# A change to a kernel

A Trainium2 kernel in raw Bass. Each change is traced through the code before it is run; then its result is given, and at the end why.

## The inputs

From the reference program:

~~~python
kernel_name = 'mk_perceiver_d1_seqx_r4_5c07e9'
~~~

The reference program's inputs, by name, type and shape:

~~~text
x: float32 [16, 64, 256]
ctx_1024: float32 [16, 256, 256]
L0_xattn_Wq: float32 [256, 256]
L0_xattn_Wk: float32 [256, 256]
L0_xattn_Wv: float32 [256, 256]
L0_attn_Wq: float32 [256, 256]
L0_attn_Wk: float32 [256, 256]
L0_attn_Wv: float32 [256, 256]
L0_attn_g_scale: float32 []
L0_ffn_gate_w: float32 [8, 256]
L0_ffn_lb_bias: float32 [8]
L0_ffn_expert_gate_w: float32 [8, 128, 256]
L0_ffn_expert_up_w: float32 [8, 128, 256]
L0_ffn_expert_down_w: float32 [8, 256, 128]
L0_ffn_shared_gate_w: float32 [256, 256]
L0_ffn_shared_up_w: float32 [256, 256]
L0_ffn_shared_down_w: float32 [256, 256]
~~~

## The kernel

This version passes the check below. Parts that the changes do not touch are left out, as marked.

~~~python
from contextlib import ExitStack
import concourse.bass as bass
from concourse import mybir
ALU = mybir.AluOpType
ACT = mybir.ActivationFunctionType
AX = mybir.AxisListType
F32 = mybir.dt.float32
F32R = mybir.dt.float32r
F16 = mybir.dt.float16
P = 128
D = 256
KC = D // P
BATCH = 16
SEQ = 64
CTX = 256
TOK = BATCH * SEQ
TILES = TOK // P
GB = P // SEQ
GK = GB * CTX
XH = 4
XD = D // XH
XP = XH // 2
SH = 16
SD = D // SH
SP_ = SH // 2
NE = 8
CH = 128
SHARED = 2
# ... lines 29 to 34 stand in the diff
XSCALE = float(XD) ** -0.5
LOG_LIFT = 2.0 ** 20
# ... lines 37 to 42 stand in the diff
            return ctx.enter_context(nc.sbuf_tensor(name, shape, dt))
        def sem(name):
# ... lines 45 to 47 left out
        rank_sb = sb("rank_sb", [P, TILES, NE])
        ones = sb("ones", [P, P])
        minus_half = sb("minus_half", [P, 2 * SH])
# ... lines 51 to 54 left out
        bias_neg = sb("bias_neg", [NE, 1])
        gate_raw = sb("gate_raw", [P, KC, NE])
        gate_hl = [sb(f"gate_{n}", [P, KC, P], F32R) for n in ("hi", "lo")]
        xs = sb("xs", [P, TILES, D])
        wx_raw = sb("wx_raw", [P, 3, KC, D])
        wx = [sb(f"wx_{n}", [P, 3, KC, D], F32R) for n in ("hi", "lo")]
        ws_raw = sb("ws_raw", [P, KC, 3 * D])
# ... lines 62 to 69 left out
        lnt = [sb(f"lnt_{n}", [P, KC, TOK], F32R) for n in ("hi", "lo")]
        ln2t = [sb(f"ln2t_{n}", [P, KC, P], F32R) for n in ("hi", "lo")]
        ctx_raw = [sb(f"ctx_raw{n}", [P, KC, GK]) for n in range(2)]
        cx = [sb(f"cx_{n}", [P, 2, KC, GK], F32R) for n in ("hi", "lo")]
        qbd = [sb(f"qbd_{n}", [P, XP, BATCH, P], F32R) for n in ("hi", "lo")]
# ... lines 75 to 82 left out
        raw = sb("raw", [P, 2 * D])
        sq = sb("sq", [P, 2 * D])
# ... lines 85 to 95 left out
        s32 = sb("s32", [P, GB, SP_, SEQ])
        sh = [sb(f"s_{n}", [P, GB, SP_, SEQ], F16) for n in ("hi", "lo")]
        rsum2 = sb("rsum2", [P, TILES, SH])
        att2 = sb("att2", [P, D])
        et = sb("et", [NE, TOK])
# ... lines 101 to 108 left out
        tally = sb("tally", [P, TILES, 2, NE])
        total = sb("total", [P, 2 * NE])
        cnt = sb("cnt", [P, NE])
        rcnt = sb("rcnt", [P, NE])
        wmean = sb("wmean", [P, NE])
        coef = sb("coef", [P, TILES, NE])
        wf_raw = [wx_raw[:, :, :, :].rearrange("p a c n -> p (a c n)")[:, n * WC:(n + 1) * WC] for n in range(2)]
        wf_own = [sb(f"wf_{n}", [P, 2, WC], F32R) for n in ("hi", "lo")]
# ... lines 117 to 124 stand in the diff
            return ps[:, b, :]
        d_const = sem("d_const")
        d_x = [sem(f"d_x{n}") for n in range(2)]
        d_wx = [sem(f"d_wx{n}") for n in range(3)]
        d_ws = sem("d_ws")
        d_ctx = [sem(f"d_ctx{n}") for n in range(2)]
# ... lines 131 to 137 left out
        cx_hi, cx_lo = sem("cx_hi"), sem("cx_lo")
        wf_hi, wf_lo = sem("wf_hi"), sem("wf_lo")
        p_lo, s_lo, p_hi, s_hi = sem("p_lo"), sem("s_lo"), sem("p_hi"), sem("s_hi")
# ... lines 141 to 143 left out
        s_done, ss_done = sem("s_done"), sem("ss_done")
        k_done, v_done = sem("k_done"), sem("v_done")
        ln2_turned, ln3_turned = sem("ln2_turned"), sem("ln3_turned")
        p_turned, pv_done, spv_done = sem("p_turned"), sem("pv_done"), sem("spv_done")
        qkv_done = sem("qkv_done")
        q_turned, k_turned = sem("q_turned"), sem("k_turned")
        logits_done, e_turned, tally_done = sem("logits_done"), sem("e_turned"), sem("tally_done")
        gate_done, up_done, down_done = sem("gate_done"), sem("up_done"), sem("down_done")
# ... lines 152 to 155 left out
        raw_ready, sq_ready, sv_hi = sem("raw_ready"), sem("sq_ready"), sem("sv_hi")
        log_ready, guess_ready = sem("log_ready"), sem("guess_ready")
        kbd_ready, et_ready = sem("kbd_ready"), sem("et_ready")
        sg_ready, h_hi = sem("sg_ready"), sem("h_hi")
        const_ready = sem("const_ready")
# ... lines 161 to 165 left out
        unit_ready, stack_hi, stack_ready = sem("unit_ready"), sem("stack_hi"), sem("stack_ready")
        ln2_lo, ln3_lo = sem("ln2_lo"), sem("ln3_lo")
        k_lo, v_lo, sv_lo = sem("k_lo"), sem("v_lo"), sem("sv_lo")
        ss_sum, ss_ready = sem("ss_sum"), sem("ss_ready")
        rsum_ready, att_ready, x_cross = sem("rsum_ready"), sem("att_ready"), sem("x_cross")
        rsum2_ready, att2_ready, x_self = sem("rsum2_ready"), sem("att2_ready"), sem("x_self")
        qt_ready = sem("qt_ready")
        route = sem("route")
        tally_ready, coef_ready = sem("tally_ready"), sem("coef_ready")
        h_ready, h_lo, x_ffn = sem("h_ready"), sem("h_lo"), sem("x_ffn")
        SLOTS = TILES + 5
        def tile_of(slot, lag):
            g = slot - lag
            return g if 0 <= g < TILES else None
        block = ctx.enter_context(nc.Block())
        @block.sync
        def _(sp):
            sp.dma_start(wx_raw[:, 1], w_cross[:, 1]).then_inc(d_wx[1], 16)
            sp.dma_start(ctx_raw[0][:, :, :], ctx_t[0]).then_inc(d_ctx[0], 16)
            for n in range(2):
                h = TILES // 2
                sp.dma_start(xs[:, n * h:(n + 1) * h, :],
                             x.rearrange("(t p) d -> p t d", p=P)[:, n * h:(n + 1) * h, :]).then_inc(d_x[n], 16)
            for n in (2, 0):
                sp.dma_start(wx_raw[:, n], w_cross[:, n]).then_inc(d_wx[n], 16)
# ... lines 191 to 210 stand in the diff
        @block.gpsimd
        def _(pool):
            def split_hi(dst, src):
                return pool.tensor_scalar(dst, src, 1.0, 0.0, ALU.mult, ALU.add)
            def inverse_std(n, g0, g1, stats_done):
                pool.wait_ge(ln_stats[n], stats_done)
                pool.tensor_scalar(veps[n][:, g0:g1], meanvar[n][:, g0:g1, 1], 1.0, EPS_LN, ALU.mult, ALU.add
# ... lines 218 to 223 left out
            def context_hi(g):
                pool.wait_ge(d_ctx[g % 2], 16 * (g // 2 + 1))
                if g >= 2:
                    pool.wait_ge(v_done, (GK // P) * (g - 1))
                split_hi(cx[0][:, g % 2], ctx_raw[g % 2][:, :, :]).then_inc(cx_hi, 1)
            def context_lo(g):
                pool.wait_ge(cx_hi, g + 1)
                pool.tensor_tensor(cx[1][:, g % 2], ctx_raw[g % 2][:, :, :], cx[0][:, g % 2].bitcast(F32),
# ... lines 232 to 242 stand in the diff
            inverse_std(0, 0, TILES // 2, TILES // 2)
            inverse_std(0, TILES // 2, TILES, TILES)
# ... lines 245 to 248 left out
            for n in range(2):
                pool.memset(gate_hl[n][:, :, :].bitcast(F32), 0.0).then_inc(zeroed, 1)
# ... lines 251 to 260 left out
            for i in range(SLOTS):
                g = tile_of(i, 1)
                if g is not None:
                    for b in range(GB):
# ... lines 265 to 267 left out
                        pool.tensor_tensor(ph[1][:, b], p32[:, b], ph[0][:, b], ALU.subtract).then_inc(p_lo, 1)
                g = tile_of(i, 4)
                if g is not None:
                    for b in range(GB):
                        pool.wait_ge(s_hi, GB * g + b + 1)
                        if g >= 1:
                            pool.wait_ge(spv_done, g)
                        pool.tensor_tensor(sh[1][:, b], s32[:, b], sh[0][:, b], ALU.subtract).then_inc(s_lo, 1)
# ... lines 276 to 281 stand in the diff
                    if g >= 2:
                        pool.wait_ge(unit_ready, g - 1)
                    pool.wait_ge(guess_ready, g + 1)
                    pool.tensor_tensor(newton[:, :], guess[:, :], guess[:, :], ALU.mult).then_inc(newton_step, 1)
                    pool.wait_ge(newton_step, 3 * g + 1)
                    pool.tensor_tensor(newton[:, :], newton[:, :], ssm[:, :], ALU.mult).then_inc(newton_step, 1)
                    pool.wait_ge(newton_step, 3 * g + 2)
                    pool.tensor_scalar(newton[:, :], newton[:, :], -0.5, 1.5, ALU.mult, ALU.add
                                       ).then_inc(newton_step, 1)
                    pool.wait_ge(newton_step, 3 * g + 3)
                    pool.tensor_tensor(rnorm[:, g % 2, :], newton[:, :], guess[:, :], ALU.mult
                                       ).then_inc(rnorm_ready, 1)
                g = tile_of(i, 4)
                if g is not None:
                    inverse_std(2, g, g + 1, g + 1)
# ... lines 297 to 305 stand in the diff
            def keys_hi(g):
                for m in range(XP):
                    act.wait_ge(k_done, XP * g + m + 1)
                    act.copy(kt[0][:, m, :], bank(m)).then_inc(k_hi, 1)
            def values_hi(g):
                for n in range(2):
# ... lines 312 to 317 stand in the diff
                act.copy(wx[0][:, n], wx_raw[:, n]).then_inc(wx_hi, 1)
            keys_hi(0)
            values_hi(0)
            for n in range(TILES // 2):
                act.wait_ge(ln1_turned, 2 * (n + 1))
                act.copy(lnt[0][:, :, n * 2 * P:(n + 1) * 2 * P].rearrange("p c (t m) -> p t c m", t=2),
                         bank(4 + n).rearrange("p (t c m) -> p t c m", t=2, c=KC)).then_inc(ln1_hi, 1)
            act.wait_ge(zeroed, 1)
            act.wait_ge(const_ready, 3)
# ... lines 327 to 334 left out
            for i in range(SLOTS):
                g = tile_of(i, 1)
                if g is not None:
                    for b in range(GB):
                        act.wait_ge(negmax_ready, GB * g + b + 1)
                        if g >= 1:
                            act.wait_ge(p_lo, GB * (g - 1) + b + 1)
                        for m in range(XP):
                            ins = act.activation(p32[:, b, m], bank(4 + b)[:, m * CTX:(m + 1) * CTX], ACT.Exp,
                                                 bias=negmax[:, g, b, m:m + 1])
# ... lines 345 to 350 stand in the diff
                        act.wait_ge(ss_done, GB * g + b + 1)
                        if g >= 1:
# ... lines 353 to 358 stand in the diff
                if g3 is not None:
                    act.wait_ge(ln3_turned, g3 + 1)
                if g2 is not None:
                    act.wait_ge(ln2_turned, g2 + 1)
                    act.copy(ln2t[0][:, :, :], bank(6)[:, D:2 * D].rearrange("p (c m) -> p c m", c=KC)
# ... lines 364 to 384 left out
                if g is not None:
# ... lines 386 to 394 left out
                    for b in range(GB):
                        for j in range(2):
                            src = bank(6)[b * SEQ:(b + 1) * SEQ, 0:D].rearrange("p (a j d) -> p a j d", j=2, d=SD)
                            act.copy(vbd[0][j * SEQ:(j + 1) * SEQ, g % 3, b, :, j, 0:SD], src[:, :, j]
# ... lines 399 to 401 left out
                        act.wait_ge(rnorm_ready, g)
                    act.activation(logs[:, :], ssm[:, :], ACT.Ln, scale=LOG_LIFT).then_inc(log_ready, 1)
# ... lines 404 to 426 stand in the diff
            def layernorm_stats(n, g):
                dve.bn_stats(stats[n][:, g, :], xs[:, g, :]).then_inc(stat_ready, 1)
                count["stat"] += 1
                dve.wait_ge(stat_ready, count["stat"])
                dve.bn_aggr(meanvar[n][:, g, :], stats[n][:, g, :]).then_inc(ln_stats[n], 1)
            def normalize(n, g, dst, ready):
                dve.wait_ge(rstd_ready[n], g + 1)
                dve.wait_ge(ln_stats[n], g + 1)
                dve.tensor_scalar(dst, xs[:, g, :], meanvar[n][:, g, 0:1], rstd[n][:, g:g + 1],
                                  ALU.subtract, ALU.mult).then_inc(ready, 1)
# ... lines 437 to 445 left out
            def values_lo(g):
                for n in range(2):
                    dve.wait_ge(v_hi, 2 * g + n + 1)
                    view = (slice(None), g % 2, slice(2 * n, 2 * n + 2), slice(None), slice(0, XD))
                    dve.tensor_tensor(vx[1][view], bank(3 - n).rearrange("p (t h d) -> p t h d", t=2, h=XH),
                                      vx[0][view], ALU.subtract).then_inc(v_lo, 1)
            def context_lo(g):
                dve.wait_ge(cx_hi, g + 1)
                dve.tensor_tensor(cx[1][:, g % 2], ctx_raw[g % 2][:, :, :], cx[0][:, g % 2].bitcast(F32),
# ... lines 455 to 462 stand in the diff
                dve.wait_ge(ln1_hi, n + 1)
                cols = slice(n * 2 * P, (n + 1) * 2 * P)
                dve.tensor_tensor(lnt[1][:, :, cols].rearrange("p c (t m) -> p t c m", t=2),
                                  bank(4 + n).rearrange("p (t c m) -> p t c m", t=2, c=KC),
                                  lnt[0][:, :, cols].bitcast(F32).rearrange("p c (t m) -> p t c m", t=2),
                                  ALU.subtract).then_inc(ln1_lo, 1)
            dve.memset(minus_half[:, :], -0.5).then_inc(const_ready, 1)
            dve.memset(ones[:, :], 1.0).then_inc(const_ready, 1)
            dve.memset(qbd[0][:, :, :, :].bitcast(F32), 0.0).then_inc(const_ready, 1)
            dve.memset(half_log[:, :], HALF_LOG).then_inc(const_ready, 1)
# ... lines 473 to 512 left out
            dve.tensor_tensor(gate_hl[1][:, :, 0:NE], gate_raw[:, :, :], gate_hl[0][:, :, 0:NE].bitcast(F32),
                              ALU.subtract).then_inc(const_ready, 1)
            def add_attention(g, psum, heads, hd, rs, scaled, rs_ready, scaled_ready, x_done):
                dve.reciprocal(rs[:, g, :], psum[:, :, hd]).then_inc(rs_ready, 1)
                dve.wait_ge(rs_ready, g + 1)
                if g >= 1:
                    dve.wait_ge(x_done, g)
                dve.tensor_tensor(scaled[:, :].rearrange("p (h d) -> p h d", h=heads), psum[:, :, 0:hd],
                                  rs[:, g, :].unsqueeze(2).to_broadcast([P, heads, hd]), ALU.mult
                                  ).then_inc(scaled_ready, 1)
# ... lines 523 to 528 stand in the diff
                    for b in range(GB):
                        dve.wait_ge(s_done, GB * g + b + 1)
# ... lines 531 to 533 left out
                if g is not None:
                    dve.wait_ge(rnorm_ready, g + 1)
                    dve.wait_ge(raw_ready, g + 1)
# ... lines 537 to 562 left out
                if g is not None:
# ... lines 564 to 567 left out
                    dve.wait_ge(unit_ready, g + 1)
                    if g >= 1:
                        dve.wait_ge(k_turned, g)
                    for a in range(2):
                        dve.tensor_copy(his[a], twice[a]).then_inc(stack_hi, 1)
# ... lines 573 to 578 stand in the diff
                    if tile_of(i, 5) is not None:
                        dve.wait_ge(ln3_hi, tile_of(i, 5) + 1)
                    dve.tensor_tensor(ln2t[1][:, :, :], bank(6)[:, D:2 * D].rearrange("p (c m) -> p c m", c=KC),
                                      ln2t[0][:, :, :].bitcast(F32), ALU.subtract).then_inc(ln2_lo, 1)
# ... lines 583 to 598 left out
                if g is not None:
# ... lines 600 to 602 left out
                    dve.tensor_reduce(ss[:, :], sq[:, :].rearrange("p (h d) -> p h d", d=SD), AX.X, ALU.add
                                      ).then_inc(ss_sum, 1)
                    dve.wait_ge(ss_sum, g + 1)
# ... lines 606 to 617 stand in the diff
                    for b in range(GB):
                        for j in range(2):
                            src = bank(6)[b * SEQ:(b + 1) * SEQ, 0:D].rearrange("p (a j d) -> p a j d", j=2, d=SD)
# ... lines 621 to 634 stand in the diff
                dve.wait_ge(route, count["route"])
            def over_experts(a):
                return a[:, :].unsqueeze(2).to_broadcast([P, TILES, NE])
            def over_tiles(a):
                return a[:, :].unsqueeze(1).to_broadcast([P, TILES, NE])
            def pick_first(src, best, hot):
                step(dve.tensor_reduce(best[:, :], src[:, :, :], AX.X, ALU.max))
                step(dve.tensor_tensor(r1[:, :, :], src[:, :, :], over_experts(best), ALU.is_equal))
# ... lines 643 to 691 stand in the diff
            step(dve.tensor_scalar(cnt[:, :], total[:, NE:], 1.0, None, ALU.max))
# ... lines 693 to 704 stand in the diff
                n = 0
                for c in range(k):
                    for a, b in PARTS:
                        mm = pe.matmul(dst, lhs(a, c), rhs(b, c), start=(n == 0), stop=(n == 3 * k - 1))
                        n += 1
                return mm
            pe.wait_ge(d_const, 16 * 6)
            def keys(g):
                pe.wait_ge(cx_lo, g + 1)
                for m in range(XP):
                    product(bank(m), lambda a, c: wx[a][:, 1, c, m * P:(m + 1) * P],
                            lambda b, c: cx[b][:, g % 2, c, :], KC).then_inc(k_done, 1)
            def values(t, g):
# ... lines 718 to 723 stand in the diff
            for t in range(GK // P):
                values(t, 0)
            pe.wait_ge(d_const, 16 * 6)
            for t in range(TILES):
                pe.wait_ge(xn1_ready, t + 1)
                for c in range(KC):
                    o = ((t % 2) * KC + c) * P
# ... lines 731 to 740 left out
            for i in range(1, SLOTS):
                g = tile_of(i, 1)
                if g is not None:
# ... lines 744 to 746 left out
                    for b in range(GB):
# ... lines 748 to 751 left out
                        mm.then_inc(s_done, 1)
                g = tile_of(i, 0)
                if g is not None:
                    if tile_of(i - 1, 2) is not None:
                        pe.wait_ge(raw_ready, tile_of(i - 1, 2) + 1)
# ... lines 757 to 759 left out
                if tile_of(i - 1, 2) is not None:
# ... lines 761 to 766 stand in the diff
                    pe.wait_ge(qt_ready, g + 1)
                    for b in range(GB):
                        for a in range(SP_):
# ... lines 770 to 775 stand in the diff
                        pe.wait_ge(q_lo, 8)
                    pe.wait_ge(v_lo, 2 * g)
                    for t in range(GK // P):
                        if t == 0 and tile_of(i - 1, 4) is not None:
                            pe.wait_ge(att2_ready, tile_of(i - 1, 4) + 1)
                        if t == 2 and tile_of(i - 1, 1) is not None:
                            pe.wait_ge(att_ready, tile_of(i - 1, 1) + 1)
# ... lines 783 to 816 left out
                if g is not None:
# ... lines 818 to 820 left out
                    if g >= 1:
                        pe.wait_ge(raw_ready, g)
                    for b, lo, hi in ((0, 0, 2 * D), (6, 2 * D, 3 * D)):
                        if b == 6 and tile_of(i, 5) is not None:
# ... lines 825 to 830 stand in the diff
                    pe.wait_ge(sv_lo, 4 * (g + 1))
                    if g >= 1:
                        pe.wait_ge(att2_ready, g)
                    if i < TILES:
                        pe.wait_ge(v_lo, 2 * i + 1)
                    for b in range(GB):
                        for a in range(SP_):
                            w = 2 * (SD + 1)
                            mm = product(bank(3)[b * SEQ:(b + 1) * SEQ, a * w:(a + 1) * w],
# ... lines 840 to 845 stand in the diff
                    pe.wait_ge(v_lo, 2 * (min(i, TILES - 1) + 1))
                    if g == 0:
                        pe.wait_ge(zeroed, 3)
                    else:
                        pe.wait_ge(att_ready, g)
                    for b in range(GB):
                        for h in range(XH):
                            mm = product(bank(2)[b * SEQ:(b + 1) * SEQ, h * (XD + 1):(h + 1) * (XD + 1)],
# ... lines 854 to 899 stand in the diff
           L0_ffn_expert_down_w, L0_ffn_shared_gate_w, L0_ffn_shared_up_w, L0_ffn_shared_down_w):
# ... lines 901 to 908 left out
    ctx_t = np.asarray(ctx_1024).reshape(TILES, GB, CTX, KC, P).transpose(0, 4, 3, 1, 2).reshape(TILES, P, KC, GK)
    sg, su, sd = (np.asarray(a) for a in (L0_ffn_shared_gate_w, L0_ffn_shared_up_w, L0_ffn_shared_down_w))
# ... lines 911 to 935 left out
~~~

## The check

Each version is built for the chip and then run in the instruction-level simulator with its race detector on. The run must end, and the outputs must be finite and agree with the reference within bounds. A version can fail by a data race, a semaphore race, a deadlock, NaN or inf, wrong values, a read of memory that it has not written, or a refusal by the build. The simulator fills memory that was never written with NaN and refuses most reads of bytes that still belong to an earlier tile. The race detector takes semaphore waits and drains, with what follows from them, as order. Queue order serves between TensorE's matmuls and transposes, except in the row-tile case below; on another engine it does not order a compute instruction's write after an earlier compute instruction's read, whatever the distance. It also counts as data races, when nothing orders them, two engines on one PSUM bank and 32-partition quadrant, reads included; two matmuls from different row tiles of one tiling mode into one bank and quadrant; and two Pool instructions in which different Q7 cores both read or both write the same 16 partitions, the cores being counted from each operand's start partition. A wait on an engine's compute instruction covers its earlier compute instructions. Most reads of SBUF or PSUM bytes last written under another tensor's name are refused, padding included.

## Change 1, to the kernel above

~~~diff
--- before.py
+++ after.py
@@ -29,6 +29,7 @@
 CHUNKS = SHARED + NE
 WC = 2 * KC * CH + D
 WBUF = 4
+EARLY = WBUF
 HALF = TOK // 2
 EPS_LN = 1e-5
 EPS_NORM = 1e-12
@@ -37,6 +38,16 @@
 HALF_LOG = 6.931471805599453
 LIFT = 8.317766166719343
 PARTS = ((0, 0), (0, 1), (1, 0))
+def step_of(c, half):
+    return EARLY * half + c if c < EARLY else 2 * c + half
+STEPS = [(c, half) for half in range(2) for c in range(EARLY)] + \
+        [(c, half) for c in range(EARLY, CHUNKS) for half in range(2)]
+def gate_up_banks(k):
+    if k < EARLY:
+        return (4, 5) if k % 2 == 0 else (2, 0)
+    return (1, 3) if k % 2 == 0 else (0, 2)
+def downs_through(c):
+    return TILES * max(c, SHARED - 1)
 def build(nc, x, ctx_t, w_cross, w_self, g_scale, gate_w, lb_bias, w_ffn, ident32, ident16, rank, out):
     with ExitStack() as ctx:
         def sb(name, shape, dt=F32):
@@ -117,8 +128,8 @@
         wf = [[wf_own[n][:, 0, :], wf_own[n][:, 1, :]]
               + [cx[n][:, u].rearrange("p c k -> p (c k)")[:, 0:WC] for u in range(2)] for n in range(2)]
         sg = p32[:, :, :, :].rearrange("p b m k -> p b (m k)")
-        h32 = s32[:, :, :, :].rearrange("p b a q -> p b (a q)")
-        hh = [qbd[n][:, :, :, :].rearrange("p m b q -> p (m b q)")[:, 0:2 * TOK].rearrange("p (u t) -> p u t", u=2)
+        h32 = [sq[:, :], raw[:, :]]
+        hh = [qbd[n][:, :, :, :].rearrange("p m b q -> p (m b q)").rearrange("p (u t) -> p u t", u=WBUF)
               for n in range(2)]
         ps = ctx.enter_context(nc.psum_tensor("ps", [P, 8, 512], F32))
         def bank(b):
@@ -191,20 +202,24 @@
             for dst, src in ((id32[:, :], ident32), (id16[:, :], ident16), (rank_sb[:, :, :], rank),
                              (g_sb[:, :], g_scale), (bias_sb[:, :], lb_bias), (gate_raw[:, :, :], gate_w)):
                 sp.dma_start(dst, src).then_inc(d_const, 16)
-            for g in range(1, TILES):
-                if g == 2:
-                    sp.dma_start(ws_raw[:, :, :], w_self).then_inc(d_ws, 16)
-                if g >= 2:
-                    sp.wait_ge(cx_lo, g - 1)
-                sp.dma_start(ctx_raw[g % 2][:, :, :], ctx_t[g]).then_inc(d_ctx[g % 2], 16)
-            for c in range(CHUNKS):
+            def load_chunk(c):
                 if c == 0:
                     sp.wait_ge(wx_lo, 3)
                 if c >= 2:
                     sp.wait_ge(wf_lo, c - 1)
                 sp.dma_start(wf_raw[c % 2], w_ffn[c]).then_inc(d_wf[c % 2], 16)
+            for g in range(1, TILES):
+                if g == 2:
+                    sp.dma_start(ws_raw[:, :, :], w_self).then_inc(d_ws, 16)
+                if g in (4, 5):
+                    load_chunk(g - 4)
+                if g >= 2:
+                    sp.wait_ge(cx_lo, g - 1)
+                sp.dma_start(ctx_raw[g % 2][:, :, :], ctx_t[g]).then_inc(d_ctx[g % 2], 16)
+            for c in range(2, CHUNKS):
+                load_chunk(c)
             for n in range(TILES // 2):
-                sp.wait_ge(x_ffn, (CHUNKS - 1) * TILES + 2 * n + 2)
+                sp.wait_ge(x_ffn, downs_through(CHUNKS - 2) + 2 * n + 2)
                 sp.dma_start(out.rearrange("(t p) d -> p t d", p=P)[:, 2 * n:2 * n + 2, :],
                              xs[:, 2 * n:2 * n + 2, :]).then_inc(d_out, 16)
             sp.wait_ge(d_out, 16 * (TILES // 2))
@@ -232,11 +247,23 @@
                                    ALU.subtract).then_inc(cx_lo, 1)
             def chunk_hi(c):
                 pool.wait_ge(d_wf[c % 2], 16 * (c // 2 + 1))
-                if c >= 2:
+                if c in (2, 3):
                     pool.wait_ge(v_done, (GK // P) * TILES)
                 if c >= WBUF:
-                    pool.wait_ge(down_done, TILES * (c - WBUF + 1))
+                    pool.wait_ge(down_done, downs_through(c - WBUF))
                 split_hi(wf[0][c % WBUF], wf_raw[c % 2]).then_inc(wf_hi, 1)
+            def early_chunk(c):
+                chunk_hi(c)
+                pool.wait_ge(wf_hi, c + 1)
+                pool.tensor_tensor(wf[1][c % WBUF], wf_raw[c % 2], wf[0][c % WBUF].bitcast(F32), ALU.subtract
+                                   ).then_inc(wf_lo, 1)
+            def early_hidden_lo(k):
+                c, half = STEPS[k]
+                tokens = slice(half * HALF, (half + 1) * HALF)
+                pool.wait_ge(s_done, GB * TILES)
+                pool.wait_ge(h_hi, k + 1)
+                pool.tensor_tensor(hh[1][:, c % WBUF, tokens], h32[k % 2],
+                                   hh[0][:, c % WBUF, tokens].bitcast(F32), ALU.subtract).then_inc(h_lo, 1)
             pool.memset(qbd[1][:, :, :, :].bitcast(F32), 0.0).then_inc(zeroed, 1)
             context_hi(0)
             pool.wait_ge(const_ready, 2)
@@ -276,6 +303,11 @@
                 if 2 <= i + 1 < TILES:
                     context_hi(i + 1)
                     context_lo(i + 1)
+                if TILES - 1 <= i <= TILES + 1:
+                    early_chunk(i - (TILES - 2))
+                if i == TILES + 2:
+                    early_hidden_lo(0)
+                    early_hidden_lo(1)
                 g = tile_of(i, 2)
                 if g is not None:
                     pool.wait_ge(ss_ready, g + 1)
@@ -297,9 +329,11 @@
                 g = tile_of(i, 1)
                 if g is not None:
                     inverse_std(1, g, g + 1, g + 1)
-                if i in (SLOTS - 3, SLOTS - 2):
-                    chunk_hi(i - (SLOTS - 3))
-            for c in range(2, CHUNKS):
+                if i == TILES - 2:
+                    early_chunk(0)
+            for k in range(2, EARLY):
+                early_hidden_lo(k)
+            for c in range(EARLY, CHUNKS):
                 chunk_hi(c)
         @block.scalar
         def _(act):
@@ -312,6 +346,23 @@
                     act.wait_ge(v_done, (GK // P) * g + 2 * n + 2)
                     act.copy(vx[0][:, g % 2, 2 * n:2 * n + 2, :, 0:XD],
                              bank(3 - n).rearrange("p (t h d) -> p t h d", t=2, h=XH)).then_inc(v_hi, 1)
+            def gate_activation(k):
+                act.wait_ge(gate_done, k + 1)
+                if k == 0:
+                    act.wait_ge(p_lo, GB * TILES)
+                if k >= 2:
+                    act.wait_ge(h_ready, k - 1)
+                act.activation(sg[:, k % 2], bank(gate_up_banks(k)[0]), ACT.Silu).then_inc(sg_ready, 1)
+            def hidden_hi(k):
+                c, half = STEPS[k]
+                act.wait_ge(h_ready, k + 1)
+                if c >= WBUF:
+                    act.wait_ge(down_done, downs_through(c - WBUF))
+                act.copy(hh[0][:, c % WBUF, half * HALF:(half + 1) * HALF], h32[k % 2]).then_inc(h_hi, 1)
+            def router_exp(n):
+                act.wait_ge(logits_done, n + 1)
+                act.activation(et[:, n * HALF:(n + 1) * HALF], bank(ROUTER_BANKS[n])[0:NE, :], ACT.Exp,
+                               bias=bias_neg[:, 0:1], scale=-1.0).then_inc(et_ready, 1)
             act.preload_act_table_set("natural_log_exp_and_others")
             for n in (1, 2, 0):
                 act.wait_ge(d_wx[n], 16)
@@ -345,6 +396,9 @@
                         ins.then_inc(exp_done, 1)
                 if 1 <= i < TILES:
                     keys_hi(i)
+                if i == TILES + 2:
+                    gate_activation(0)
+                    gate_activation(1)
                 g = tile_of(i, 4)
                 if g is not None:
                     for b in range(GB):
@@ -353,6 +407,10 @@
                             act.wait_ge(s_lo, GB * (g - 1) + b + 1)
                         act.activation(s32[:, b], bank(6 + b).rearrange("p (a q) -> p a q", q=SEQ), ACT.Exp,
                                        bias=g_shift[:, 0:1], scale=g_sb[:, 0:1]).then_inc(sexp_done, 1)
+                if i == TILES + 3:
+                    router_exp(0)
+                    gate_activation(2)
+                    gate_activation(3)
                 if 1 <= i < TILES:
                     values_hi(i)
                 g2, g3 = tile_of(i, 2), tile_of(i, 5)
@@ -404,23 +462,18 @@
                     act.wait_ge(log_ready, g + 1)
                     act.activation(guess[:, :], logs[:, :], ACT.Exp, scale=-0.5, bias=half_log[:, 0:1]
                                    ).then_inc(guess_ready, 1)
-            for n in range(2):
-                act.wait_ge(logits_done, n + 1)
-                act.activation(et[:, n * HALF:(n + 1) * HALF], bank(4 + n)[0:NE, :], ACT.Exp,
-                               bias=bias_neg[:, 0:1], scale=-1.0).then_inc(et_ready, 1)
-            act.wait_ge(p_lo, GB * TILES)
-            act.wait_ge(s_done, GB * TILES)
-            for c in range(CHUNKS):
-                for n in range(2):
-                    act.wait_ge(gate_done, 2 * c + n + 1)
-                    if c >= 1:
-                        act.wait_ge(h_ready, 2 * (c - 1) + n + 1)
-                    act.activation(sg[:, n], bank(n), ACT.Silu).then_inc(sg_ready, 1)
-                for n in range(2):
-                    act.wait_ge(h_ready, 2 * c + n + 1)
-                    if c >= 2:
-                        act.wait_ge(down_done, TILES * (c - 1))
-                    act.copy(hh[0][:, c % 2, n * HALF:(n + 1) * HALF], h32[:, n]).then_inc(h_hi, 1)
+                if i == TILES + 2:
+                    hidden_hi(0)
+                    hidden_hi(1)
+                if i == TILES + 3:
+                    hidden_hi(2)
+                    hidden_hi(3)
+            router_exp(1)
+            for k in range(EARLY, len(STEPS)):
+                gate_activation(k)
+                if k > EARLY:
+                    hidden_hi(k - 1)
+            hidden_hi(len(STEPS) - 1)
         @block.vector
         def _(dve):
             count = {"stat": 0, "route": 0}
@@ -455,8 +508,8 @@
                                   ALU.subtract).then_inc(cx_lo, 1)
             def chunk_lo(c):
                 dve.wait_ge(wf_hi, c + 1)
-                if c >= WBUF:
-                    dve.wait_ge(down_done, TILES * (c - WBUF + 1))
+                dve.wait_ge(wf_lo, c)
+                dve.wait_ge(down_done, downs_through(c - WBUF))
                 dve.tensor_tensor(wf[1][c % WBUF], wf_raw[c % 2], wf[0][c % WBUF].bitcast(F32),
                                   ALU.subtract).then_inc(wf_lo, 1)
             def ln1_part(n):
@@ -523,6 +576,38 @@
                 dve.wait_ge(scaled_ready, g + 1)
                 dve.tensor_tensor(xs[:, g, :], xs[:, g, :], scaled[:, :], ALU.add).then_inc(x_done, 1)
                 dve.wait_ge(x_done, g + 1)
+            def hidden(k):
+                dve.wait_ge(sg_ready, k + 1)
+                dve.wait_ge(up_done, k + 1)
+                if k == 0:
+                    dve.wait_ge(ss_sum, TILES)
+                if k == 1:
+                    dve.wait_ge(unit_ready, TILES)
+                if k >= 2:
+                    dve.wait_ge(h_hi, k - 1)
+                    dve.wait_ge(h_lo, k - 1)
+                dve.tensor_tensor(h32[k % 2], sg[:, k % 2], bank(gate_up_banks(k)[1]), ALU.mult
+                                  ).then_inc(h_ready, 1)
+            def hidden_lo(k):
+                c, half = STEPS[k]
+                tokens = slice(half * HALF, (half + 1) * HALF)
+                dve.wait_ge(h_hi, k + 1)
+                if k == EARLY:
+                    dve.wait_ge(h_lo, k)
+                dve.tensor_tensor(hh[1][:, c % WBUF, tokens], h32[k % 2],
+                                  hh[0][:, c % WBUF, tokens].bitcast(F32), ALU.subtract).then_inc(h_lo, 1)
+            def add_shared(half):
+                for t in range(half * TILES // 2, (half + 1) * TILES // 2):
+                    dve.wait_ge(down_done, 2 * (t // 2) + 2)
+                    y = bank(4 + t % 4 // 2)[:, (t % 2) * D:(t % 2 + 1) * D]
+                    dve.tensor_tensor(xs[:, t, :], y, xs[:, t, :], ALU.add).then_inc(x_ffn, 1)
+            def add_expert(c):
+                for t in range(TILES):
+                    dve.wait_ge(down_done, downs_through(c - 1) + 2 * (t // 2) + 2)
+                    dve.wait_ge(x_ffn, downs_through(c - 2) + t + 1 if c > SHARED else t + 1)
+                    dve.scalar_tensor_tensor(out=xs[:, t, :], in0=bank(4 + t // 2)[:, (t % 2) * D:(t % 2 + 1) * D],
+                                             scalar=coef[:, t, c - SHARED:c - SHARED + 1], in1=xs[:, t, :],
+                                             op0=ALU.mult, op1=ALU.add).then_inc(x_ffn, 1)
             for i in range(SLOTS):
                 g = tile_of(i, 1)
                 if g is not None:
@@ -573,6 +658,9 @@
                     for a in range(2):
                         dve.wait_ge(stack_hi, 2 * g + a + 1)
                         dve.tensor_tensor(los[a], twice[a], his[a], ALU.subtract).then_inc(stack_ready, 1)
+                if i == TILES + 2:
+                    hidden(0)
+                    hidden(1)
                 g = tile_of(i, 2)
                 if g is not None:
                     dve.wait_ge(ln2_hi, g + 1)
@@ -606,12 +694,6 @@
                     if g >= 1:
                         dve.wait_ge(rnorm_ready, g)
                     dve.tensor_scalar(ssm[:, :], ss[:, :], EPS_NORM ** 2, None, ALU.max).then_inc(ss_ready, 1)
-                g = tile_of(i, 4)
-                if g is not None:
-                    dve.wait_ge(spv_done, g + 1)
-                    add_attention(g, bank(3)[:, 0:SH * (SD + 1)].rearrange("p (h d) -> p h d", h=SH), SH, SD,
-                                  rsum2, att2, rsum2_ready, att2_ready, x_self)
-                    layernorm_stats(2, g)
                 g = tile_of(i, 2)
                 if g is not None:
                     dve.wait_ge(sv_hi, 4 * (g + 1))
@@ -621,14 +703,22 @@
                             view = (slice(j * SEQ, (j + 1) * SEQ), g % 3, b, slice(None), j, slice(0, SD))
                             dve.tensor_tensor(vbd[1][view], src[:, :, j], vbd[0][view], ALU.subtract
                                               ).then_inc(sv_lo, 1)
+                if i == TILES + 3:
+                    hidden(2)
+                g = tile_of(i, 4)
+                if g is not None:
+                    dve.wait_ge(spv_done, g + 1)
+                    add_attention(g, bank(3)[:, 0:SH * (SD + 1)].rearrange("p (h d) -> p h d", h=SH), SH, SD,
+                                  rsum2, att2, rsum2_ready, att2_ready, x_self)
+                    layernorm_stats(2, g)
                 g = tile_of(i, 1)
                 if g is not None:
                     dve.wait_ge(pv_done, g + 1)
                     add_attention(g, bank(2)[:, 0:XH * (XD + 1)].rearrange("p (h d) -> p h d", h=XH), XH, XD,
                                   rsum, att, rsum_ready, att_ready, x_cross)
                     layernorm_stats(1, g)
-                if i in (SLOTS - 3, SLOTS - 2):
-                    chunk_lo(i - (SLOTS - 3))
+                if i == TILES + 3:
+                    hidden(3)
             def step(ins):
                 ins.then_inc(route, 1)
                 count["route"] += 1
@@ -643,49 +733,31 @@
                 step(dve.tensor_tensor(r1[:, :, :], r1[:, :, :], rank_sb[:, :, :], ALU.mult))
                 step(dve.tensor_reduce(pick[:, :], r1[:, :, :], AX.X, ALU.max))
                 step(dve.tensor_tensor(hot[:, :, :], r1[:, :, :], over_experts(pick), ALU.is_equal))
-            def gate_times_up(c):
-                for n in range(2):
-                    dve.wait_ge(sg_ready, 2 * c + n + 1)
-                    dve.wait_ge(up_done, 2 * c + n + 1)
-                    if c >= 1:
-                        dve.wait_ge(h_hi, 2 * (c - 1) + n + 1)
-                        dve.wait_ge(h_lo, 2 * (c - 1) + n + 1)
-                    dve.tensor_tensor(h32[:, n], sg[:, n], bank(2 + n), ALU.mult).then_inc(h_ready, 1)
-                for n in range(2):
-                    dve.wait_ge(h_hi, 2 * c + n + 1)
-                    dve.tensor_tensor(hh[1][:, c % 2, n * HALF:(n + 1) * HALF], h32[:, n],
-                                      hh[0][:, c % 2, n * HALF:(n + 1) * HALF].bitcast(F32), ALU.subtract
-                                      ).then_inc(h_lo, 1)
-            def add_chunk(c):
-                for t in range(TILES):
-                    dve.wait_ge(down_done, TILES * c + 2 * (t // 2) + 2)
-                    if c >= 1:
-                        dve.wait_ge(x_ffn, TILES * (c - 1) + t + 1)
-                    y = bank(4 + t // 2)[:, (t % 2) * D:(t % 2 + 1) * D]
-                    if c < SHARED:
-                        ins = dve.tensor_tensor(xs[:, t, :], y, xs[:, t, :], ALU.add)
-                    else:
-                        ins = dve.scalar_tensor_tensor(out=xs[:, t, :], in0=y,
-                                                       scalar=coef[:, t, c - SHARED:c - SHARED + 1],
-                                                       in1=xs[:, t, :], op0=ALU.mult, op1=ALU.add)
-                    ins.then_inc(x_ffn, 1)
-            dve.wait_ge(s_lo, GB * TILES)
-            gate_times_up(0)
+            add_shared(0)
+            hidden(4)
+            hidden_lo(4)
             dve.wait_ge(e_turned, TILES)
             step(dve.tensor_scalar(r1[:, :, :], bank(6)[:, 0:TILES * NE].rearrange("p (t e) -> p t e", t=TILES),
                                    1.0, None, ALU.add))
             step(dve.reciprocal(S[:, :, :], r1[:, :, :]))
             pick_first(S, top[0], onehot[0])
+            hidden(5)
+            hidden_lo(5)
             step(dve.scalar_tensor_tensor(out=rest[:, :, :], in0=onehot[0][:, :, :], scalar=-2.0, in1=S[:, :, :],
                                           op0=ALU.mult, op1=ALU.add))
             pick_first(rest, top[1], onehot[1])
+            hidden(6)
+            hidden_lo(6)
             step(dve.tensor_tensor(den[:, :], top[0][:, :], top[1][:, :], ALU.add))
             step(dve.tensor_scalar(den[:, :], den[:, :], 1e-8, None, ALU.add))
             step(dve.reciprocal(rden[:, :], den[:, :]))
             step(dve.tensor_tensor(tally[:, :, 1, :], onehot[0][:, :, :], onehot[1][:, :, :], ALU.add))
             step(dve.tensor_tensor(r1[:, :, :], S[:, :, :], tally[:, :, 1, :], ALU.mult))
             dve.tensor_tensor(tally[:, :, 0, :], r1[:, :, :], over_experts(rden), ALU.mult).then_inc(tally_ready, 1)
-            gate_times_up(1)
+            add_shared(1)
+            hidden(7)
+            hidden_lo(7)
+            chunk_lo(4)
             dve.wait_ge(tally_done, 1)
             step(dve.tensor_reduce(total[:, :], bank(7)[:, 0:TILES * 2 * NE].rearrange("p (t e) -> p e t", t=TILES),
                                    AX.X, ALU.add))
@@ -693,12 +765,15 @@
             step(dve.reciprocal(rcnt[:, :], cnt[:, :]))
             step(dve.tensor_tensor(wmean[:, :], total[:, 0:NE], rcnt[:, :], ALU.mult))
             step(dve.tensor_tensor(coef[:, :, :], tally[:, :, 1, :], over_tiles(wmean), ALU.mult))
-            for c in range(CHUNKS):
+            for c in range(SHARED, CHUNKS):
+                if c + 3 < CHUNKS:
+                    chunk_lo(c + 3)
                 if c + 2 < CHUNKS:
-                    chunk_lo(c + 2)
-                if 2 <= c + 1 < CHUNKS:
-                    gate_times_up(c + 1)
-                add_chunk(c)
+                    for half in range(2):
+                        hidden(step_of(c + 2, half))
+                    for half in range(2):
+                        hidden_lo(step_of(c + 2, half))
+                add_expert(c)
         @block.tensor
         def _(pe):
             def product(dst, lhs, rhs, k):
@@ -718,6 +793,47 @@
                 product(bank(3 - t // 2)[:, (t % 2) * D:(t % 2 + 1) * D],
                         lambda a, c: cx[a][:, g % 2, c, t * P:(t + 1) * P],
                         lambda b, c: wx[b][:, 2, c, :], KC).then_inc(v_done, 1)
+            def gate_or_up(k, u):
+                c, half = STEPS[k]
+                if u == 0:
+                    pe.wait_ge(wf_lo, c + 1)
+                if k == 0:
+                    pe.wait_ge(ln3_lo, TILES // 2)
+                if k == 1:
+                    pe.wait_ge(att_ready, TILES) if u == 0 else pe.wait_ge(raw_ready, TILES)
+                if k == EARLY:
+                    pe.wait_ge(et_ready, 1) if u == 0 else pe.wait_ge(att2_ready, TILES)
+                elif k == EARLY + 1:
+                    pe.wait_ge(h_ready, EARLY)
+                elif k >= 2:
+                    pe.wait_ge(sg_ready, k - 1) if u == 0 else pe.wait_ge(h_ready, k - 1)
+                product(bank(gate_up_banks(k)[u]),
+                        lambda a, kc: wf[a][c % WBUF][:, (u * KC + kc) * CH:(u * KC + kc + 1) * CH],
+                        lambda b, kc: lnt[b][:, kc, half * HALF:(half + 1) * HALF], KC
+                        ).then_inc((gate_done, up_done)[u], 1)
+            def gate_and_up(k):
+                gate_or_up(k, 0)
+                gate_or_up(k, 1)
+            def logits(n):
+                product(bank(ROUTER_BANKS[n]), lambda a, c: gate_hl[a][:, c, :],
+                        lambda b, c: lnt[b][:, c, n * HALF:(n + 1) * HALF], KC).then_inc(logits_done, 1)
+            def down_shared(half):
+                pe.wait_ge(h_lo, step_of(SHARED - 1, half) + 1)
+                if half == 0:
+                    pe.wait_ge(h_ready, 3)
+                else:
+                    pe.wait_ge(x_ffn, TILES // 2)
+                for t in range(half * TILES // 2, (half + 1) * TILES // 2):
+                    product(bank(4 + t % 4 // 2)[:, (t % 2) * D:(t % 2 + 1) * D],
+                            lambda a, c: hh[a][:, c, t * P:(t + 1) * P],
+                            lambda b, c: wf[b][c][:, 2 * KC * CH:], SHARED).then_inc(down_done, 1)
+            def down(c):
+                pe.wait_ge(h_lo, step_of(c, 1) + 1)
+                for t in range(TILES):
+                    pe.wait_ge(x_ffn, downs_through(c - 2) + 2 * (t // 2) + 2 if c > SHARED else TILES)
+                    product(bank(4 + t // 2)[:, (t % 2) * D:(t % 2 + 1) * D],
+                            lambda a, k: hh[a][:, c % WBUF, t * P:(t + 1) * P],
+                            lambda b, k: wf[b][c % WBUF][:, 2 * KC * CH:], 1).then_inc(down_done, 1)
             pe.wait_ge(wx_lo, 1)
             keys(0)
             pe.wait_ge(wx_lo, 2)
@@ -761,6 +877,10 @@
                     pe.wait_ge(sv_lo, 4 * (tile_of(i - 1, 2) + 1))
                 if tile_of(i - 1, 5) is not None:
                     pe.wait_ge(ln3_lo, tile_of(i - 1, 5) + 1)
+                if i == TILES + 2:
+                    gate_and_up(1)
+                if i == TILES + 3:
+                    gate_or_up(3, 0)
                 g = tile_of(i, 4)
                 if g is not None:
                     pe.wait_ge(kbd_ready, 2 * (g + 1))
@@ -770,6 +890,14 @@
                             mm = pe.matmul(bank(6 + b)[:, a * SEQ:(a + 1) * SEQ], kbd[:, a, b, :, :],
                                            qt[:, a, b * SEQ:(b + 1) * SEQ], start=True, stop=True)
                         mm.then_inc(ss_done, 1)
+                if i == TILES + 1:
+                    gate_and_up(0)
+                if i == TILES + 2:
+                    gate_or_up(2, 0)
+                if i == TILES + 3:
+                    pe.wait_ge(const_ready, 10)
+                    logits(0)
+                    gate_or_up(3, 1)
                 g = tile_of(i, 0)
                 if g is not None:
                     if i == 1:
@@ -825,6 +953,8 @@
                             pe.wait_ge(ln3_lo, tile_of(i, 5) + 1)
                         product(bank(b)[:, 0:hi - lo], lambda a, c: ln2t[a][:, c, :],
                                 lambda r, c: ws[r][:, c, lo:hi], KC).then_inc(qkv_done, 1)
+                if i == TILES + 2:
+                    gate_or_up(2, 1)
                 g = tile_of(i, 4)
                 if g is not None:
                     pe.wait_ge(s_lo, GB * (g + 1))
@@ -840,6 +970,8 @@
                                          lambda s, c: sh[s][:, b, a, :],
                                          lambda r, c: vbd[r][:, g % 3, b, a, :, :], 1)
                     mm.then_inc(spv_done, 1)
+                if i == TILES + 3:
+                    down_shared(0)
                 g = tile_of(i, 1)
                 if g is not None:
                     pe.wait_ge(pt_ready, GB * (g + 1))
@@ -854,46 +986,28 @@
                                          lambda a, c: pt[:, b, a, c, h, :],
                                          lambda r, c: vx[r][:, g % 2, b * KC + c, h, :], KC)
                     mm.then_inc(pv_done, 1)
-            pe.wait_ge(const_ready, 10)
-            for n in range(2):
-                pe.wait_ge(ln3_lo, (n + 1) * TILES // 2)
-                product(bank(4 + n), lambda a, c: gate_hl[a][:, c, :],
-                        lambda b, c: lnt[b][:, c, n * HALF:(n + 1) * HALF], KC).then_inc(logits_done, 1)
-            def gate_and_up(c):
-                pe.wait_ge(wf_lo, c + 1)
-                for n in range(2):
-                    for u, done in enumerate((gate_done, up_done)):
-                        if c >= 1:
-                            pe.wait_ge(sg_ready, 2 * (c - 1) + n + 1) if u == 0 else \
-                                pe.wait_ge(h_ready, 2 * (c - 1) + n + 1)
-                        product(bank(2 * u + n),
-                                lambda a, k: wf[a][c % WBUF][:, (u * KC + k) * CH:(u * KC + k + 1) * CH],
-                                lambda b, k: lnt[b][:, k, n * HALF:(n + 1) * HALF], KC).then_inc(done, 1)
-            def down(c):
-                pe.wait_ge(h_lo, 2 * (c + 1))
-                for t in range(TILES):
-                    if c >= 1:
-                        pe.wait_ge(x_ffn, TILES * (c - 1) + 2 * (t // 2) + 2)
-                    product(bank(4 + t // 2)[:, (t % 2) * D:(t % 2 + 1) * D],
-                            lambda a, k: hh[a][:, c % 2, t * P:(t + 1) * P],
-                            lambda b, k: wf[b][c % WBUF][:, 2 * KC * CH:], 1).then_inc(down_done, 1)
-            gate_and_up(0)
+            pe.wait_ge(ln3_lo, TILES)
+            logits(1)
+            gate_and_up(4)
+            gate_and_up(5)
+            pe.wait_ge(et_ready, 2)
             for t in range(TILES):
-                pe.wait_ge(et_ready, t // (TILES // 2) + 1)
                 pe.transpose(bank(6)[:, t * NE:(t + 1) * NE], et[:, t * P:(t + 1) * P], id32[0:NE, 0:NE]
                              ).then_inc(e_turned, 1)
-            gate_and_up(1)
+            gate_and_up(6)
+            down_shared(1)
+            gate_and_up(7)
             pe.wait_ge(tally_ready, 1)
             pe.matmul(bank(7)[:, 0:TILES * 2 * NE], ones[:, :], tally[:, :, :, :], start=True, stop=True
                       ).then_inc(tally_done, 1)
-            pe.wait_ge(et_ready, 2)
-            pe.wait_ge(route, 1)
-            for c in range(CHUNKS):
-                if 2 <= c + 1 < CHUNKS:
-                    gate_and_up(c + 1)
-                if c == 0:
+            for c in range(SHARED, CHUNKS):
+                if c + 2 < CHUNKS:
+                    for half in range(2):
+                        gate_and_up(step_of(c + 2, half))
+                if c == SHARED:
                     pe.wait_ge(route, ROUTE_TOTALS)
                 down(c)
+ROUTER_BANKS = (1, 6)
 ROUTE_TOTALS = 2 + 5 + 1 + 5 + 5 + 1
 def kernel(x, ctx_1024, L0_xattn_Wq, L0_xattn_Wk, L0_xattn_Wv, L0_attn_Wq, L0_attn_Wk, L0_attn_Wv,
            L0_attn_g_scale, L0_ffn_gate_w, L0_ffn_lb_bias, L0_ffn_expert_gate_w, L0_ffn_expert_up_w,
~~~

### Trace

1. Hunks, in order.
 - Constants: `EARLY = 4`, `STEPS` (20 entries: k 0-3 are chunks 0-3 half 0, k 4-7 chunks 0-3 half 1, k 8 is (4, 0)), `gate_up_banks`, `downs_through`.
 - Buffers: `h32` moves from `s32` to `sq` and `raw`; `hh` becomes four slots over `qbd`.
 - SP: chunks 0 and 1 are loaded inside the context loop; the output waits change.
 - Pool: `early_chunk` and `early_hidden_lo` for k 0-3 are added; `chunk_hi` runs from 4 on.
 - ACT: `gate_activation`, `hidden_hi` and `router_exp` go into slots 10 and 11, then a tail loop over k 4-19.
 - DVE: `hidden`, `hidden_lo`, `add_shared`, `add_expert`; self-attention's add moves; the router is interleaved with steps 4-7.
 - PE: `gate_or_up`, `logits`, `down_shared`, `down`, banks 0-6; new tail.

2. Shapes. `qbd` holds 2*16*128 = 4096 elements, which is 4 slots of 1024 tokens. `sq` and `raw` are 512 wide, which is HALF. `sg` is 2 x 512. All views fit.

3. Is raw chunk data overwritten early? `load_chunk(0)` waits `wx_lo` 3, and chunk 1 follows on the same queue. Chunk 2 waits `wf_lo` 1, raised by Pool's `early_chunk(0)` after `wf_hi` 1, so both reads of that half are over. Chunk 4 waits `wf_lo` 3. Closed by `sp.wait_ge(wf_lo, c - 1)`.

4. Slots 2 and 3 of `wf` are `cx`. `if c in (2, 3): pool.wait_ge(v_done, ...)` asks for 4*8 = 32, which PE reaches at slot 7; Pool asks at slots 8 and 9. Keys precede values on PE, so their reads are covered too.

5. Does anything still read `sq`, `raw`, `p32` or `qbd`? `hidden(0)` waits `ss_sum` 8, the last reduce of `sq`. `hidden(1)` waits `unit_ready` 8 for `raw`. `gate_activation(0)` waits `p_lo` 16. For `qbd`, Pool waits `s_done` 16; ACT gets it through `h_ready`, since DVE waited on all of `s_done` by slot 8. No gap among the printed lines.

6. PSUM, early part. k=0 writes banks 4 and 5 at PE slot 9. PE had waited `pt_ready` 16 at slot 8, which follows the exponentials' reads of those banks. k=1 writes banks 2 and 0 after `att_ready` 8 and `raw_ready` 8. k=2 returns to 4 and 5 after `sg_ready` 1 and `h_ready` 1. `logits(0)` writes bank 1 after `qt_ready` and `kbd_ready` for tile 7; which bank the q/k transposes use is in omitted lines. `down_shared(0)` takes 4 and 5 after `h_ready` 3, which means gate and up of k=2 are both read.

7. Do slots 10 and 11 block? PE slot 10: gate 1 needs `wf_lo` 2, from Pool slot 7. ACT then activates 0 and 1, DVE multiplies, ACT makes `h_hi` 1 and 2, Pool makes `h_lo` 1 and 2. Pool's slot-10 `s_lo` comes before its hidden work, so PE's self-attention product is not held. Slot 11: gate 3 needs `wf_lo` 4 (Pool slot 9); ACT's `router_exp(0)` needs only `logits(0)`; `hidden(2)` needs `sg_ready` 3. These waits run forward.

8. Shared counters. `h_lo` goes from Pool to DVE: `if k == EARLY: dve.wait_ge(h_lo, k)` orders it. `wf_lo` likewise by `dve.wait_ge(wf_lo, c)`. Two sources, but ordered.

9. Tail, k=4 to 6. ACT runs `gate_activation(k)` and then `hidden_hi(k - 1)`, so `h_hi` k comes only after `gate_done` k+1.
 - `hidden_lo(4)` needs `h_hi` 5, hence `gate_done` 6: PE's step 5 needs `h_ready` 4. Present.
 - `hidden_lo(5)` needs `h_hi` 6, hence `gate_done` 7: PE's step 6 needs `sg_ready` 5 and comes after the transposes. Present.
 - `hidden_lo(6)` needs `h_hi` 7, hence `gate_done` 8: PE's `down_shared(1)` needs `h_lo` 6 and `x_ffn` 4, then step 7 needs `sg_ready` 6. Present.

10. The same for k=7: can `hidden_lo(7)` get `h_hi` 8? The eighth increment is `hidden_hi(7)`. In `for k in range(EARLY, len(STEPS))` that call is made at k=8, behind `gate_activation(8)`, which starts with `act.wait_ge(gate_done, k + 1)`, i.e. 9. The ninth `gate_done` is PE's step 8, chunk 4, whose first wait is `pe.wait_ge(wf_lo, c + 1)`, i.e. `wf_lo` 5.

11. Who brings `wf_lo` to 5? Pool's `early_chunk` runs for chunks 0 to 3 only, at slots 6 to 9, giving 4. Pool's tail calls `chunk_hi`, which raises `wf_hi` alone. The fifth increment is DVE's `chunk_lo(4)`. DVE's text is `hidden(7)`, `hidden_lo(7)`, `chunk_lo(4)`: it stands behind the wait for `h_hi` 8.

12. Is there another way out? DVE's queue is strict FIFO according to the Trainium skill's PSUM page, and semaphore waits stand in the program order of an engine's stream, so `chunk_lo(4)` cannot pass `hidden_lo(7)`. ACT cannot pass `gate_activation(8)` either. PE has passed the tally matmul and stands at step 8. The circle is DVE on `h_hi` 8, ACT on `gate_done` 9, PE on `wf_lo` 5, back to DVE. No schedule avoids it.

13. Do the later rounds show the same fault? In `for c in range(SHARED, CHUNKS)` DVE issues `chunk_lo(c + 3)` before the `hidden_lo` calls. At c=2, `hidden_lo(9)` needs `h_hi` 10, `gate_done` 11, `wf_lo` 6, and `chunk_lo(5)` stands earlier. Only the first hand-over has the wrong order. At the end ACT calls `hidden_hi(19)` after the loop, which is consistent.

14. Remaining counts. `downs_through(1)` = 8 and each expert adds 8, so `down(2)` waits `x_ffn` 8 and `add_expert(2)` waits `down_done` 10 first. The last output wait is 8*8 + 8 = 72, which equals 8 shared plus 64 expert additions. The counts agree, though the run does not reach them.

15. Weighing. The early banks, aliases and counters close on printed waits, apart from the q/k transposes' bank. The circle of steps 10 to 12 is certain on every schedule, and no data or semaphore race shows before it. The forecast is that DVE, ACT and PE stop with `h_hi` at 7, `gate_done` at 8 and `wf_lo` at 4: a deadlock.

Verdict before the run: it deadlocks (chance of passing: 3 in 100).

### Result

The version deadlocked.

~~~text
DeadlockException: Deadlock detected!
simulate(): machine quiescent with 6 timeline(s) still parked — deadlock:
  Core 0: PE waits for DVE, DVE waits for ACT, ACT waits for PE.
  Core 0: PE is stuck at I-4302 (EventSemaphore, just before kernel.py:783): wf_lo (Sem124) is 4 and must be >= 5. DVE I-1848 (TensorTensor, kernel.py:513) would add 1, but comes 2 instructions after I-1844, where DVE is stuck; 5 more instructions would add to it.
  Core 0: DVE is stuck at I-1844 (TensorTensor, kernel.py:597): h_hi (Sem168) is 7 and must be >= 8. ACT I-920 (TensorCopy, kernel.py:361) would add 1, but comes 2 instructions after I-917, where ACT is stuck; 12 more instructions would add to it.
  Core 0: ACT is stuck at I-917 (EventSemaphore, just before kernel.py:355): gate_done (Sem148) is 8 and must be >= 9. PE I-4308 (Matmult, kernel.py:783) would add 1, but comes 6 instructions after I-4302, where PE is stuck; 11 more instructions would add to it.
  Core 0: PL is stuck at I-439 (EventSemaphore, just before kernel.py:229): d_wf0 (Sem109) is 48 and must be >= 64. SP I-90 (DMACopy, kernel.py:210) would add 16, but SP is stuck at it; 1 more instruction would add to it.
  Core 0: SP is stuck at I-90 (DMACopy, kernel.py:210): wf_lo (Sem124) is 4 and must be >= 5. DVE I-1848 (TensorTensor, kernel.py:513) would add 1, but comes 2 instructions after I-1844, where DVE is stuck; 5 more instructions would add to it.
~~~

## Trying a fix

Steps 10 to 12 found it: DVE stands at `h_hi` 7 of 8, ACT at `gate_done` 8 of 9, PE and SP at `wf_lo` 4 of 5; Pool's `d_wf0` follows SP. `chunk_lo(4)` must precede `hidden_lo(7)`; step 13 clears later rounds.

~~~diff
--- before.py
+++ after.py
@@ -757,6 +757,6 @@
             add_shared(1)
             hidden(7)
+            chunk_lo(4)
             hidden_lo(7)
-            chunk_lo(4)
             dve.wait_ge(tally_done, 1)
             step(dve.tensor_reduce(total[:, :], bank(7)[:, 0:TILES * 2 * NE].rearrange("p (t e) -> p e t", t=TILES),
~~~

`chunk_lo(4)` needs `wf_hi` 5, `wf_lo` 4 and `down_done` 8. `down_shared(1)` gives the last with `h_lo` 6 and `x_ffn` 4, both raised earlier. Then PE's step 8 runs, ACT reaches `hidden_hi(7)` and `h_hi` becomes 8. In later rounds each `chunk_lo` precedes the dependent `hidden_lo`, and the output count ends at 72. The remaining risk is a race or wrong value in the expert tail, which the failed run never reached; the printed waits make that unlikely. Chance of passing: 90 in 100.

The patched version passed the check.

The run confirms the swap: `chunk_lo(4)` no longer stands behind `hidden_lo(7)`, and the expert tail ends without a race or a wrong value, though the patched version was not run on a chip. The patch cures the fault. It takes no overlap from the change: `hidden_lo(7)` waits for `h_hi` 8, which through ACT's `gate_done` 9 and PE's `wf_lo` 5 needs `chunk_lo(4)`, and so `wf_hi` 5, in either order.

## Why change 1 failed

The rule comes from the code: where one engine issues a result after a wait for the next step, nothing that the next step needs may stand behind the consumer's wait for that result. Before the change ACT copied both halves of a chunk before activating the next one, and DVE issued `chunk_lo(c + 2)` before `gate_times_up(c + 1)`. A chip's engines would hang likewise; the Trainium skill's hang guide names an unsatisfiable set of semaphore waits as a cause (not run).

The trace in hindsight. The forecast was right, by the right cause; steps 10 to 12 decided it. Recounted, 20 steps, 72 `x_ffn` increments and `downs_through(1)` = 8 hold. One detail of step 1 is false: PE's banks are not only 0-6, since `down` writes `bank(4 + t // 2)`, which reaches bank 7, as does the tally matmul. The forecast does not rest on it.

Step 6 left the q/k transposes' bank to omitted lines, and steps 5 and 6 rest partly on left-out waits. The failing run already settles that slots 10 and 11 do not block, as step 7 held, since all three engines got past them. The patched version keeps ACT's skewed loop and runs to the end, which bears out both step 13, that only the first hand-over has the wrong order, and the counts of step 14.

To carry over. When one engine's loop is skewed so that a step's result is issued after a wait for the next step, trace every round, the hand-over round included: check that whatever the next step needs is not issued by the consumer behind its wait for that result.
